# A change to a kernel

A Trainium2 kernel in raw Bass. Each change is traced through the code before it is run; then its result is given, and at the end why.

## The inputs

From the reference program:

~~~python
kernel_name = 'mk_prb_d2_jaxref_r8_b1c2cc'
~~~

The reference program's inputs, by name, type and shape:

~~~text
L0_attn_x: float32 [8, 256, 256]
L0_attn_W: float32 [256, 256]
L0_attn_lam_logit: float32 [4]
L0_attn_eta: float32 [4]
L0_attn_gamma: float32 [256]
L0_attn_beta: float32 [256]
L0_ffn_Wg: float32 [8, 256, 256]
L0_ffn_Wu: float32 [8, 256, 256]
L0_ffn_Wd: float32 [8, 256, 256]
L0_ffn_Ga: float32 [2, 256, 64]
L0_ffn_Gb: float32 [2, 64, 256]
L0_ffn_Ua: float32 [2, 256, 64]
L0_ffn_Ub: float32 [2, 64, 256]
L0_ffn_Da: float32 [2, 256, 64]
L0_ffn_Db: float32 [2, 64, 256]
L0_ffn_Wr: float32 [256, 8]
L0_ffn_temperature: float32 [1]
L1_attn_Wr: float32 [256, 256]
L1_attn_Wk: float32 [256, 256]
L1_attn_Wv: float32 [256, 256]
L1_attn_Wo: float32 [256, 256]
L1_attn_decay: float32 [256]
L1_attn_gn_weight: float32 [256]
L1_attn_gn_bias: float32 [256]
L1_ffn_gate_w: float32 [8, 256]
L1_ffn_expert_w: float32 [8, 256, 256]
L1_ffn_expert_b: float32 [8, 256]
~~~

## The kernel

This version passes the check below. Parts that the changes do not touch are left out, as marked.

~~~python
import math
from contextlib import ExitStack
import numpy as np
import concourse.bass as bass
from concourse import mybir
from concourse.alu_op_type import AluOpType as ALU
F32 = mybir.dt.float32
F32R = mybir.dt.float32r
I32 = mybir.dt.int32
U32 = mybir.dt.uint32
ACT = mybir.ActivationFunctionType
AX = mybir.AxisListType
P = 128
BATCH, TIME, D = 8, 256, 256
E = 8
RANK = 64
LORA = 6
KC = D // P
GB = 2
# ... lines 20 to 26 stand in the diff
BIAS_ROWS = (0, 32, 64)
BIAS_K = 96
LN_EPS = 1e-5
GN_EPS = 1e-5
CENTER = 1.0 / math.e
LOWER = 0.5 - math.log(4.0 / 3.0)
LOWER_LOGIT = math.log(LOWER / (1.0 - LOWER))
ORDER = (2, 3, 4, 5, 6, 7, 0, 1)
# ... lines 35 to 41 stand in the diff
MATS = len(NAMES)
WHOLE = slice(0, TILES)
HALVES = (slice(0, TILES // 2), slice(TILES // 2, TILES))
LORA_NAMES = ("gate0", "up0", "gate1", "up1", "down0", "down1")
# ... lines 46 to 56 left out
        self.eng, self.sem, self.count = eng, sem, 0
# ... lines 58 to 61 left out
def build(nc, x, weights, lora_gu, lora_down, small, bias, gamma_row, beta_row, out):
    ctx = ExitStack()
    with ctx:
        def sb(name, shape, dt=F32):
            return ctx.enter_context(nc.sbuf_tensor(name, shape, dt))
        def sem(name):
            return ctx.enter_context(nc.semaphore(name))
        w_hi = sb("w_hi", [P, MATS, KC, D], F32R)
        w_lo_at = nc.sbuf_base
        w_lo = sb("w_lo", [P, MATS, KC, D], F32R)
        w_raw = nc.alloc_sbuf_tensor_at("w_raw", [P, MATS, KC * D], F32, offset=w_lo_at)
        routers = sb("routers", [P, 2, KC, 2, E], F32R)
        toep_hi = sb("toep_hi", [P, TIME], F32R)
        toep_lo = sb("toep_lo", [P, TIME], F32R)
        gamma = sb("gamma", [P, D])
        beta = sb("beta", [P, D])
        carry_gain = sb("carry_gain", [P, KC, TIME])
# ... lines 79 to 87 left out
        bias_w = sb("bias_w", [BIAS_K, D], F32R)
        bias_raw = sb("bias_raw", [P, D])
        mean_w = bias_raw[:, 0:P]
        xres = sb("xres", [P, TILES, D])
        ln = sb("ln", [P, TILES, D])
        xT_hi = sb("xT_hi", [P, KC, GT], F32R)
        xT_lo = sb("xT_lo", [P, KC, GT], F32R)
        y_at = nc.sbuf_base
        sb("y_area", [P, 2, KC, GT])
        yT_hi = nc.alloc_sbuf_tensor_at("yT_hi", [P, KC, GT], F32R, offset=y_at)
        yT_lo = nc.alloc_sbuf_tensor_at("yT_lo", [P, KC, GT], F32R, offset=y_at + KC * GT * 4)
        gu_factors = nc.alloc_sbuf_tensor_at("gu_factors", [P, 4, D], F32, offset=y_at)
        down_factors = nc.alloc_sbuf_tensor_at("down_factors", [RANK, 4, D], F32, offset=y_at + 4 * D * 4)
        scan_part = nc.alloc_sbuf_tensor_at("scan_part", [P, TILES, D], F32, offset=y_at)
        z_hi = yT_hi[:, :, :].rearrange("p k (b d) -> p k b d", b=GB)
        z_lo = yT_lo[:, :, :].rearrange("p k (b d) -> p k b d", b=GB)
        mid_at = nc.sbuf_base
        mid = sb("mid", [P, KC, GT])
        mid_hi = sb("mid_hi", [P, 2, KC, GT], F32R)
        mid_lo = sb("mid_lo", [P, 2, KC, GT], F32R)
        acc = sb("acc", [P, TILES, D])
# ... lines 109 to 120 left out
        stats1 = sb("stats1", [P, TILES, 6])
# ... lines 122 to 144 left out
        weight0 = sb("weight0", [P, TILES, E])
# ... lines 146 to 151 left out
        G0, U0, G1, U1, D0, D1, M0, M1 = [
            ctx.enter_context(nc.psum_tensor(n, [P, 512], F32))
            for n in ("G0", "U0", "G1", "U1", "D0", "D1", "M0", "M1")]
        GU = [G0, U0, G1, U1]
        DN = [D0, D1]
        MT = [M0, M1]
# ... lines 158 to 203 left out
        scan_added = sem("scan_added")
# ... lines 205 to 207 left out
        silu_ready = sem("silu_ready")
        mid_ready = sem("mid_ready")
        mid_hi_ready = sem("mid_hi_ready")
        mid_lo_ready = sem("mid_lo_ready")
        down_ps = sem("down_ps")
        down_added = sem("down_added")
# ... lines 214 to 217 left out
        logit1_ps = sem("logit1_ps")
# ... lines 219 to 231 left out
        att_hi_ready = sem("att_hi_ready")
        att_lo_ready = sem("att_lo_ready")
        y_ps = sem("y_ps")
# ... lines 235 to 240 stand in the diff
            return tile[:, WHERE[name], k, cols]
        def load_x(eng, g, half):
# ... lines 243 to 248 stand in the diff
        @block.sync
        def _(sp):
            def load_chunk(c):
                first, end = CHUNKS[c]
                sp.dma_start(w_raw[:, first:end, :], weights[:, first:end, :]).then_inc(chunk_loaded[c], 16)
            def load_gu(e):
                rows = slice(e * RANK, (e + 1) * RANK)
# ... lines 256 to 281 left out
        def _(pool):
# ... lines 283 to 290 left out
            nc.gpsimd.affine_select(out=carry_gain[:, 0, :], in_=carry_gain[:, 0, :],
                                    compare_op=ALU.not_equal, fill=1.0, base=0, pattern=[[-1, TIME]],
                                    channel_multiplier=1).then_inc(const_made, 1)
            def add_beta(g):
                pool.wait_ge(xn_ready, at(g, 2, 2))
                pool.wait_ge(xn_act_ready, at(g, 2, 2))
                for t in range(TILES):
                    last = nc.gpsimd.tensor_tensor(xres[:, t, :], xres[:, t, :], beta[:, :], ALU.add)
                last.then_inc(beta_added, 1)
            def split_low(first, end):
                for n in range(first, end):
                    pool.wait_ge(high_ready, n + 1)
                    flat = w_lo[:, n, :, :].rearrange("p k d -> p (k d)")
                    nc.gpsimd.tensor_tensor(flat, w_raw[:, n, :],
                                            w_hi[:, n, :, :].rearrange("p k d -> p (k d)").bitcast(F32),
# ... lines 306 to 311 left out
            pool.wait_ge(mid_ready, at(0, 2 * E, 2 * 1 + 2))
# ... lines 313 to 315 left out
            pool.wait_ge(mid_ready, at(0, 2 * E, 2 * 4 + 1))
# ... lines 317 to 327 left out
            def scan_add(g):
                pool.wait_ge(gamma_loaded, 16)
                for t in range(TILES):
# ... lines 331 to 337 stand in the diff
                        .then_inc(scan_added, 1)
            def att_low(g):
                for c in range(KC):
                    pool.wait_ge(att_hi_ready, at(g, KC, c + 1))
# ... lines 342 to 350 stand in the diff
                    pool.wait_ge(gain_ready, 1)
                    split_low(34, 36)
                    add_beta(1)
# ... lines 354 to 356 left out
        def _(pe):
# ... lines 358 to 363 left out
            def passes(out_ap, pairs, first=True, last=True):
                n = 0
                for a_hi, a_lo, b_hi, b_lo in pairs:
                    for a, b in ((a_hi, b_hi), (a_hi, b_lo), (a_lo, b_hi)):
                        ins = nc.tensor.matmul(out_ap, a, b, start=(first and n == 0),
                                               stop=(last and n == 3 * len(pairs) - 1))
                        n += 1
                return ins
            def lora(i):
                src, row = LORA_FACTORS[i]
                a, b = src[row:row + RANK, 2 * (i % 2), :], src[row:row + RANK, 2 * (i % 2) + 1, :]
                for k in range(KC):
                    ins = nc.tensor.matmul(LORA_PS[i][:, k * D:(k + 1) * D], a[:, k * P:(k + 1) * P], b,
                                           start=True, stop=True)
                ins.then_inc(lora_ps, 1)
            def transpose_x(g):
                for k in range(KC):
                    for t in range(TILES):
                        if k == 0:
                            if t < 2:
                                pe.wait_ge(xn_ready, at(g, 2, t + 1))
                            else:
                                pe.wait_ge(xn_act_ready, at(g, 2, t - 1))
# ... lines 387 to 400 stand in the diff
                    for half in range(2):
                        cols = slice((2 * b + half) * P, (2 * b + half + 1) * P)
                        ins = passes(MT[b][:, half * D:(half + 1) * D],
                                     [(xT_hi[:, k, cols], xT_lo[:, k, cols], w_at(w_hi, "mix", k),
                                       w_at(w_lo, "mix", k)) for k in range(KC)])
                    ins.then_inc(z_ps, 1)
            def scan(g):
                pe.wait_ge(z_lo_ready, at(g, GB, GB))
                now = (toep_hi[:, 0:P], toep_lo[:, 0:P])
                before = (toep_hi[:, P:TIME], toep_lo[:, P:TIME])
                passes(M0[:, :], [(*now, yT_hi[:, 0, :], yT_lo[:, 0, :])]).then_inc(h_ps, 1)
                passes(M1[:, :], [(*before, yT_hi[:, 0, :], yT_lo[:, 0, :]),
                                  (*now, yT_hi[:, 1, :], yT_lo[:, 1, :])]).then_inc(h_ps, 1)
            def first_gate_up():
                for up in range(2):
                    n = WHERE[NAMES[up]]
                    cols = slice(0, P)
                    for k in range(KC):
                        pe.wait_ge(high_ready, n + 1)
                        pe.wait_ge(xT_hi_ready, k + 1)
                        nc.tensor.matmul(GU[up][:, :], w_hi[:, n, k, cols], xT_hi[:, k, :], start=k == 0, stop=False)
                    for k in range(KC):
                        pe.wait_ge(vector_low_ready, n + 1)
                        nc.tensor.matmul(GU[up][:, :], w_lo[:, n, k, cols], xT_hi[:, k, :], start=False, stop=False)
                    for k in range(KC):
                        pe.wait_ge(xT_lo_ready, k + 1)
                        ins = nc.tensor.matmul(GU[up][:, :], w_hi[:, n, k, cols], xT_lo[:, k, :], start=False,
                                               stop=k == KC - 1)
                    ins.then_inc(gu_ps, 1)
            def gate_up(g, e, chunks=range(KC)):
                for q in [2 * c + up for c in chunks for up in range(2)]:
                    c, up = q // 2, q % 2
                    if e:
                        pe.wait_ge(mid_ready if up else silu_ready, at(g, 2 * E, 2 * (e - 1) + c + 1))
                    name = f"{'up' if up else 'gate'}{ORDER[e]}"
                    if c == 0:
                        need(name)
                    passes(GU[q][:, :], [(w_at(w_hi, name, k, slice(c * P, (c + 1) * P)),
                                          w_at(w_lo, name, k, slice(c * P, (c + 1) * P)),
                                          xT_hi[:, k, :], xT_lo[:, k, :]) for k in range(KC)])\
                        .then_inc(gu_ps, 1)
            def down(g, e):
                need(f"down{ORDER[e]}")
                pe.wait_ge(mid_lo_ready, at(g, 2 * E, 2 * e + 2))
                for t in range(TILES):
                    if t % 2 == 0 and e:
                        pe.wait_ge(down_added, at(g, 2 * E, 2 * (e - 1) + t // 2 + 1))
                    cols = slice(t * P, (t + 1) * P)
                    ins = passes(DN[t // 2][:, (t % 2) * D:(t % 2 + 1) * D],
                                 [(mid_hi[:, e % 2, k, cols], mid_lo[:, e % 2, k, cols],
# ... lines 451 to 456 stand in the diff
                    for k in range(KC):
                        ins = nc.tensor.transpose(MT[k][:, t * P:(t + 1) * P], ln[:, t, k * P:(k + 1) * P],
# ... lines 459 to 467 stand in the diff
                    if c == 0:
                        need(name)
                    passes(bank[:, cols], [(w_at(w_hi, name, k, slice(c * P, (c + 1) * P)),
                                            w_at(w_lo, name, k, slice(c * P, (c + 1) * P)),
                                            yT_hi[:, k, cols], yT_lo[:, k, cols]) for k in range(KC)])\
                        .then_inc(rkv_ps, 1)
            def expert_pair(g, job):
# ... lines 475 to 478 left out
                bank = (GU + MT)[job % 6]
# ... lines 480 to 485 left out
                cols = slice(t * P, (t + 1) * P)
                first = WHERE[f"expert{2 * pair}"]
                passes(bank[:, :].rearrange("p (e d) -> p e d", e=2),
                       [(yT_hi[:, k, cols], yT_lo[:, k, cols],
                         w_hi[:, first:first + 2, k, :], w_lo[:, first:first + 2, k, :]) for k in range(KC)])\
# ... lines 491 to 502 left out
            def project_o(g):
# ... lines 504 to 507 left out
                for t in range(TILES):
                    cols = slice(t * P, (t + 1) * P)
                    o = DN[t // 2][:, (t % 2) * D:(t % 2 + 1) * D]
                    nc.tensor.matmul(o, gatesT[:, cols], bias_w[:, :], start=True, stop=False)
                    ins = passes(o, [(att_hi[:, k, cols], att_lo[:, k, cols], w_at(w_hi, "o", k),
                                      w_at(w_lo, "o", k)) for k in range(KC)], first=False)
# ... lines 514 to 516 left out
            for _ in range(WARMUPS):
                nc.tensor.matmul(D1[:, :], xT_lo[:, 0, 0:P], xT_lo[:, 0, :], start=True, stop=True)
            pe.wait_ge(const_made, 5)
            transpose_x(0)
            first_gate_up()
            gate_up(0, 0, [1])
# ... lines 523 to 531 stand in the diff
                        pe.wait_ge(lora_gu_loaded[0], 16)
                        for i in (0, 1):
                            lora(i)
                    if g == 0 and e == 3:
# ... lines 536 to 541 left out
                        pe.wait_ge(lora_down_loaded, 16)
                        for i in (4, 5):
                            lora(i)
                    if e == 1:
# ... lines 546 to 561 stand in the diff
                    router(D0, 0, xT_hi, xT_lo, logit0_ps)
                    transpose_y(g)
                    gate_up(nxt, 0, [1])
                    logits(g)
                    pe.wait_ge(silu_ready, at(nxt, 2 * E, 2))
                    pe.wait_ge(mid_ready, at(nxt, 2 * E, 2))
                    pe.wait_ge(logit0_ready, at(nxt, 1, 1))
                    pe.wait_ge(down_added, at(g, 2 * E, 2 * E))
# ... lines 570 to 586 stand in the diff
                        transpose_gates(g)
                    if job == 5:
                        moments(g, 0)
# ... lines 590 to 597 left out
        def _(act):
            def copy(o, i):
                return nc.scalar.activation(o, i, ACT.Copy)
# ... lines 601 to 603 left out
            def high(n):
# ... lines 605 to 608 left out
                copy(w_hi[:, n, :, :].rearrange("p k d -> p (k d)"), w_raw[:, n, :]).then_inc(high_ready, 1)
            def x_high(g):
                for k in range(KC):
                    act.wait_ge(xT_ps, at(g, KC, k + 1))
                    copy(xT_hi[:, k, :], MT[k][:, :]).then_inc(xT_hi_ready, 1)
            def z_high(g):
                for b in range(GB):
                    act.wait_ge(z_ps, at(g, GB, b + 1))
                    copy(z_hi[:, :, b, :], halves_of(MT[b])).then_inc(z_hi_ready, 1)
            def silu(g, e, c, mid_used=True):
                act.wait_ge(gu_ps, at(g, 4 * E, 4 * e + 2 * c + 1))
                if mid_used:
                    act.wait_ge(mid_lo_ready, at(g, 2 * E, 2 * (e - 1) + c + 1 if e else 0))
                nc.scalar.activation(mid[:, c, :], GU[2 * c][:, :], ACT.Silu).then_inc(silu_ready, 1)
# ... lines 623 to 628 stand in the diff
            def route_exp(g):
                act.wait_ge(route_dve, at(g, 1, 1))
                nc.scalar.activation(th_e[:, 0, :, :], dist[:, :, :], ACT.Tanh, scale=-1.0 / (2 * 0.1))\
# ... lines 632 to 634 left out
            def scan_norm(g):
                act.wait_ge(scan_stats_ready, at(g, 1, 1))
                for t in range(TILES):
                    nc.scalar.activation(scan_part[:, t, :], MT[t % 2][:, (t // 2) * D:(t // 2 + 1) * D],
# ... lines 639 to 646 left out
            nc.scalar.activation(shift0[:, 0:1], temp, ACT.Silu).then_inc(table_loaded, 1)
# ... lines 648 to 655 left out
            silu(0, 0, 0, mid_used=False)
            high(4)
            silu(0, 0, 1, mid_used=False)
# ... lines 659 to 665 left out
            silu(0, 1, 1)
            for c in range(KC):
                mid_high(0, 1, c)
# ... lines 669 to 684 stand in the diff
                            high(n)
                    if e == 2 and nxt is not None:
# ... lines 687 to 692 stand in the diff
                for part, tiles in enumerate([WHOLE] if nxt is not None else HALVES):
                    cols = slice(tiles.start * P, tiles.stop * P)
                    for k in range(KC):
                        act.wait_ge(yT_ps, at(g, KC, KC * part + k + 1))
                        copy(yT_hi[:, k, cols], MT[k][:, cols]).then_inc(yT_hi_ready, 1)
                if nxt is not None:
                    mid_high(nxt, 0, 0)
                    route_start(nxt)
                    silu(nxt, 0, 1)
# ... lines 702 to 708 stand in the diff
                    act.wait_ge(gap_ready, at(g, 1, 1))
                    nc.scalar.activation(th1[:, :], gap[:, :], ACT.Tanh, scale=0.5).then_inc(th1_ready, 1)
                if nxt is not None:
                    tanh_r(0, at(nxt, 2 * E, 1))
                    tanh_gap()
                    route_exp(nxt)
# ... lines 715 to 721 stand in the diff
                act.wait_ge(gain_ready, at(g, 1, 1))
                for c in range(KC):
                    for b in range(GB):
# ... lines 725 to 727 left out
                for c in range(KC):
                    act.wait_ge(normed, at(g, 4, GB * (c + 1)))
                    copy(att_hi[:, c, :], ln[:, 2 * c:2 * c + 2, :].rearrange("p b t -> p (b t)"))\
                        .then_inc(att_hi_ready, 1)
            for g in range(GROUPS):
                group(g, g + 1 if g < GROUPS - 1 else None, split_weights=g == 0)
        @block.vector
        def _(dve):
# ... lines 736 to 742 left out
            def rsqrt(link, y, var, eps, n):
                w, t, q = [newton[:, i, 0:n] for i in range(3)]
                link(v.tensor_scalar(w, var, eps, None, ALU.add))
                link(v.tensor_scalar(y.bitcast(I32), w.bitcast(I32), -0.5, float(0x5F3759DF), ALU.mult, ALU.add))
                link(v.tensor_tensor(t, y, w, ALU.mult))
                link(v.tensor_tensor(t, t, y, ALU.mult))
                link(v.scalar_tensor_tensor(q, t, -10.0 / 3.0, t, ALU.add, ALU.mult))
                link(v.scalar_tensor_tensor(y, q, 5.0, y, ALU.add, ALU.mult))
                link(v.tensor_tensor(t, y, w, ALU.mult))
                link(v.scalar_tensor_tensor(q, t, -0.5 * 0.375 ** 3, y, ALU.mult, ALU.mult))
                link(v.scalar_tensor_tensor(y, q, 1.5 * 0.375, y, ALU.add, ALU.mult))
            def norm_stats(link, tiles, stats, mv, rstd):
                for t in range(TILES):
                    ins = v.bn_stats(stats[:, t, :], tiles[t])
                norm_end(link, ins, stats, mv, rstd)
            def norm_end(link, last_stats, stats, mv, rstd, tiles=WHOLE):
                link(last_stats)
                carry_wait()
                for t in range(tiles.start, tiles.stop):
                    ins = v.bn_aggr(mv[:, t, :], stats[:, t, :])
                link(ins)
                rsqrt(link, rstd[:, tiles], mv[:, tiles, 1], LN_EPS, tiles.stop - tiles.start)
            def low(o, i, hi):
                return v.tensor_tensor(o, i, hi.bitcast(F32), ALU.subtract)
            def x_stats(g):
                for t in range(TILES):
                    if t % 2 == 0:
                        dve.wait_ge(x_loaded[t // 2], at(g, 16, 16))
                    ins = v.bn_stats(stats0[:, t, :], xres[:, t, :])
# ... lines 772 to 781 left out
            def x_low(g):
                for k in range(KC):
                    dve.wait_ge(xT_hi_ready, at(g, KC, k + 1))
                    low(xT_lo[:, k, :], MT[k][:, :], xT_hi[:, k, :]).then_inc(xT_lo_ready, 1)
            def z_low(g):
                for b in range(GB):
                    dve.wait_ge(z_hi_ready, at(g, GB, b + 1))
                    low(z_lo[:, :, b, :], halves_of(MT[b]), z_hi[:, :, b, :]).then_inc(z_lo_ready, 1)
# ... lines 790 to 810 left out
            def route_start(g, bank=D0):
                dve.wait_ge(logit0_ps, at(g, 1, 1))
                front(v.tensor_scalar(halves[:, :, :, :].rearrange("p t a e -> p (t a e)"),
                                      bank[:, 0:TILES * 2 * E], inv_temp[:, 0:1], None, ALU.mult))
                v.tensor_tensor(logit0[:, :, :], halves[:, :, 0, :], halves[:, :, 1, :], ALU.add)\
# ... lines 816 to 820 left out
            def route_middle(g):
                dve.wait_ge(route_act, at(g, 3, 1))
                front(v.tensor_scalar(dist[:, :, :], th0[:, :, :], 0.5, 0.5 - CENTER, ALU.mult, ALU.add))
# ... lines 824 to 826 left out
            def route_best(g):
                dve.wait_ge(route_act, at(g, 3, 3))
                front(v.tensor_scalar(den_e[:, :, :, :], th_e[:, :, :, :], -1.0, 1.0, ALU.mult, ALU.add))
                front(v.reciprocal(den_e[:, :, :, :], den_e[:, :, :, :]))
                front(v.scalar_tensor_tensor(th_e[:, :, :, :].rearrange("p a t e -> p (a t e)"),
                                             th_e[:, :, :, :].rearrange("p a t e -> p (a t e)"), 1.0,
                                             den_e[:, :, :, :].rearrange("p a t e -> p (a t e)"),
                                             ALU.add, ALU.mult))
                front(v.tensor_tensor(w, w, zone[:, :, :], ALU.mult))
                front(v.tensor_reduce(none_in[:, :], w, AX.X, ALU.add))
                front(v.tensor_scalar(none_in[:, :], none_in[:, :], 1e-8, None, ALU.is_lt))
                top_two(front, fall)
            def route_end(g):
                front(v.tensor_tensor(zone[:, :, :], picked[:, :, 0, :], picked[:, :, 1, :], ALU.add))
                front(v.tensor_tensor(fall, fall, zone[:, :, :], ALU.mult))
                def norm(row):
                    front(v.tensor_reduce(sums[:, :], row, AX.X, ALU.add))
# ... lines 844 to 848 left out
                front(v.tensor_scalar(none_in[:, :], none_in[:, :], -1.0, 1.0, ALU.mult, ALU.add))
                front(v.tensor_tensor(w, w, per_tile(none_in[:, :]), ALU.mult))
                front(v.tensor_tensor(w, w, fall, ALU.add))
                norm(w)
                ins = v.tensor_tensor(weight0[:, :, :], w, per_tile(sums[:, :]), ALU.mult)
# ... lines 854 to 858 left out
            def mid_mul(g, e, chunks=range(KC)):
                for c in chunks:
                    dve.wait_ge(silu_ready, at(g, 2 * E, 2 * e + c + 1))
                    dve.wait_ge(gu_ps, at(g, 4 * E, 4 * e + 2 * c + 2))
                    v.tensor_tensor(mid[:, c, :], mid[:, c, :], GU[2 * c + 1][:, :], ALU.mult)\
                        .then_inc(mid_ready, 1)
            def mid_low(g, e, chunks=range(KC)):
                for c in chunks:
                    dve.wait_ge(mid_hi_ready, at(g, 2 * E, 2 * e + c + 1))
                    low(mid_lo[:, e % 2, c, :], mid[:, c, :], mid_hi[:, e % 2, c, :]).then_inc(mid_lo_ready, 1)
            def down_add(g, e, halves=range(2)):
                if e == 0:
                    dve.wait_ge(beta_added, at(g, 1, 1))
                for t in [2 * h + i for h in halves for i in range(2)]:
                    if t % 2 == 0:
                        dve.wait_ge(down_ps, at(g, 2 * E, 2 * e + t // 2 + 1))
                    ins = v.scalar_tensor_tensor(acc[:, t, :], DN[t // 2][:, (t % 2) * D:(t % 2 + 1) * D],
                                                 weight0[:, t, ORDER[e]:ORDER[e] + 1],
                                                 (acc if e else xres)[:, t, :],
# ... lines 878 to 883 stand in the diff
                for t in (2 * h, 2 * h + 1):
                    ins = v.bn_stats(stats1[:, t, :], acc[:, t, :])
                return ins
            def y_norm(g, last_stats, tiles=WHOLE):
                norm_end(back, last_stats, stats1, mv1, rstd1, tiles)
                for t in range(tiles.start, tiles.stop):
                    v.tensor_scalar(ln[:, t, :], acc[:, t, :], mv1[:, t, 0:1], rstd1[:, t:t + 1],
                                    ALU.subtract, ALU.mult).then_inc(yn_ready, 1)
            def y_low(g, part=0, tiles=WHOLE):
                cols = slice(tiles.start * P, tiles.stop * P)
                for k in range(KC):
                    dve.wait_ge(yT_hi_ready, at(g, KC, KC * part + k + 1))
                    low(yT_lo[:, k, cols], MT[k][:, cols], yT_hi[:, k, cols]).then_inc(yT_lo_ready, 1)
            def gates_start(g):
                dve.wait_ge(logit1_ps, at(g, 1, 1))
                back(v.tensor_copy(halves[:, :, :, :].rearrange("p t a e -> p (t a e)"), M1[:, 0:TILES * 2 * E]))
                v.tensor_tensor(logit1[:, :, :], halves[:, :, 0, :], halves[:, :, 1, :], ALU.add)\
# ... lines 901 to 904 left out
            def gates_end(g):
                dve.wait_ge(th1_ready, at(g, 1, 1))
                v.tensor_scalar(top_w[:, :, 0], th1[:, :], 0.5, 0.5, ALU.mult, ALU.add)
                back(v.tensor_scalar(top_w[:, :, 1], th1[:, :], -0.5, 0.5, ALU.mult, ALU.add))
                back(v.tensor_tensor(picked[:, :, :, :], picked[:, :, :, :],
                                     top_w[:, :, :].unsqueeze(3).broadcast_to([P, TILES, 2, E]), ALU.mult))
                back(v.tensor_tensor(gates[:, :, :], picked[:, :, 0, :], picked[:, :, 1, :], ALU.add))
            def spread_gates(g):
                back(v.memset(gates_wide, 0.0))
                parts = gates_wide.rearrange("p t (n c) -> p t n c", n=len(BIAS_ROWS))[:, :, :, 0:E]
                for n in range(3):
                    ins = v.tensor_copy(parts[:, :, n, :].bitcast(F32R), gates[:, :, :])
                back(ins)
                low(parts[:, :, 2, :].bitcast(F32R), gates[:, :, :], parts[:, :, 2, :].bitcast(F32R))\
                    .then_inc(gates_ready, 1)
            def attention(g, c, parts=1):
                dve.wait_ge(rkv_ps, at(g, 6, 6 * (parts - 1) + 3 * c + 2))
                back(v.tensor_tensor(att[:, c, :, :], GU[2 * c + 1][:, :].rearrange("p (b t) -> p b t", b=GB),
                                     carry_gain[:, c, :].unsqueeze(1).broadcast_to([P, GB, TIME]), ALU.mult))
                dve.wait_ge(rkv_ps, at(g, 6, 6 * (parts - 1) + 3 * c + 3))
                back(v.tensor_tensor(att[:, c, :, :], att[:, c, :, :],
                                     DN[c][:, :].rearrange("p (b t) -> p b t", b=GB), ALU.mult))
                for b in range(GB):
                    ins = v.tensor_tensor_scan(att[:, c, b, :], decay[:, c:c + 1].broadcast_to([P, TIME]),
                                               att[:, c, b, :], 0.0, ALU.mult, ALU.add)
                back(ins)
                dve.wait_ge(r_ready, at(g, KC, c + 1))
                v.scalar_tensor_tensor(ln[:, 2 * c:2 * c + 2, :].rearrange("p b t -> p (b t)"), mid[:, c, :], 1.0,
                                       ln[:, 2 * c:2 * c + 2, :].rearrange("p b t -> p (b t)"),
                                       ALU.add, ALU.mult).then_inc(att_out, 1)
                dve.wait_ge(att_out, at(g, KC, c + 1))
                for b in range(GB):
                    ins = v.bn_stats(stats_g[:, b, 6 * c:6 * c + 6], att[:, c, b, :])
# ... lines 938 to 943 left out
            def moments_middle(g):
# ... lines 945 to 948 left out
                v.tensor_tensor(spread_g[:, :], spread_g[:, :], mv_g[:, :, 1], ALU.add)\
# ... lines 950 to 959 left out
            def pair_add(g, job):
                pair, t = job // TILES, job % TILES
                dve.wait_ge(y_ps, at(g, JOBS, job + 1))
                for i in range(2):
                    if i:
                        back(ins)
                    ins = v.scalar_tensor_tensor(acc[:, t, :], (GU + MT)[job % 6][:, i * D:(i + 1) * D],
                                                 gates[:, t, 2 * pair + i:2 * pair + i + 1], acc[:, t, :],
                                                 ALU.mult, ALU.add)
                ins.then_inc(y_added, 1)
            def result(g):
                dve.wait_ge(y_added, at(g, JOBS, JOBS))
                for t in range(TILES):
                    if t % 2 == 0:
                        dve.wait_ge(proj_ps, at(g, 2, t // 2 + 1))
                    v.tensor_tensor(ln[:, t, :], acc[:, t, :], DN[t // 2][:, (t % 2) * D:(t % 2 + 1) * D],
                                    ALU.add).then_inc(result_ready, 1)
            def make_scan_matrix(scans):
                if 0 in scans:
                    dve.wait_ge(lam_tanh, 1)
                    dve.wait_ge(const_made, 5)
                    setup(v.tensor_scalar(lam[:, 0, :], lam[:, 0, :], 0.5, 0.5, ALU.mult, ALU.add))
                unit, run = carry_gain[:, 0, :], carry_gain[:, 1, :]
                for k in scans:
                    setup(v.tensor_tensor_scan(run, lam[:, 0, k:k + 1].broadcast_to([P, TIME]), unit, 0.0,
                                               ALU.mult, ALU.add))
                    setup(v.scalar_tensor_tensor(gamma[:, :], run, lam[:, 1, k:k + 1],
                                                 gamma[:, :] if k else unit, ALU.mult, ALU.add))
                if SCANS - 1 in scans:
                    setup(v.tensor_copy(toep_hi[:, :], gamma[:, :]))
                    low(toep_lo[:, :], gamma[:, :], toep_hi[:, :]).then_inc(toep_made, 1)
            def make_carry_gain(c):
                if c == 0:
                    dve.wait_ge(toep_made, 1)
                    dve.wait_ge(decay_tanh, 1)
                    setup(v.tensor_scalar(decay, decay, 0.5, 0.5, ALU.mult, ALU.add))
                    setup(v.tensor_scalar(decay, decay, 1e-7, None, ALU.max))
                p = carry_gain[:, c, :]
                d = decay[:, c:c + 1].broadcast_to([P, TIME - 1])
                setup(v.memset(p[:, 0:1], 1.0))
                setup(v.tensor_tensor_scan(p[:, 1:TIME], d, d, 1.0, ALU.mult, ALU.min))
                setup(v.tensor_scalar(p, p, 1e10, 1.0, ALU.mult, ALU.min))
            def split_routers():
                dve.wait_ge(small_loaded, 16)
                setup(v.reciprocal(inv_temp[:, :], temp))
                hi, lo = [routers[:, :, :, part, :].rearrange("p n k e -> p (n k) e") for part in range(2)]
                setup(v.tensor_copy(hi, router_raw))
                low(lo, router_raw, hi).then_inc(routers_ready, 1)
            def add_lora(i):
# ... lines 1009 to 1011 left out
                v.tensor_tensor(w_raw[:, n, :], w_raw[:, n, :], LORA_PS[i][:, :], ALU.add).then_inc(lora_added, 1)
            def vector_low(n):
                dve.wait_ge(high_ready, n + 1)
                low(w_lo[:, n, :, :].rearrange("p k d -> p (k d)"), w_raw[:, n, :],
                    w_hi[:, n, :, :].rearrange("p k d -> p (k d)")).then_inc(vector_low_ready, 1)
            v.memset(xT_lo[:, 0, :].bitcast(F32), 0.0).then_inc(warm_made, 1)
# ... lines 1018 to 1024 left out
            mid_low(0, 0)
            route_start(0, M0)
            mid_mul(0, 1, [0])
            route_middle(0)
# ... lines 1029 to 1035 stand in the diff
                            add_lora(2 * e - 6)
                            add_lora(2 * e - 5)
# ... lines 1038 to 1070 stand in the diff
                    y_norm(g, y_add(g, 1))
                    mid_mul(nxt, 0, [0])
                    y_low(g)
# ... lines 1074 to 1077 left out
                if nxt is not None:
# ... lines 1079 to 1083 left out
                else:
                    attention(g, 0, parts=2)
                    gates_start(g)
                    attention(g, 1, parts=2)
# ... lines 1088 to 1096 left out
                if nxt is not None:
# ... lines 1098 to 1101 left out
def kernel(L0_attn_x, L0_attn_W, L0_attn_lam_logit, L0_attn_eta, L0_attn_gamma, L0_attn_beta, L0_ffn_Wg,
# ... lines 1103 to 1110 left out
    for e in range(E):
        mats[f"gate{e}"], mats[f"up{e}"], mats[f"down{e}"] = a(L0_ffn_Wg)[e], a(L0_ffn_Wu)[e], a(L0_ffn_Wd)[e]
        mats[f"expert{e}"] = a(L1_ffn_expert_w)[e]
    weights = np.ascontiguousarray(
        np.stack([mats[n] for n in NAMES]).reshape(MATS, KC, P, D).transpose(2, 0, 1, 3).reshape(P, MATS, KC * D))
# ... lines 1116 to 1120 left out
    router = np.stack([a(L0_ffn_Wr).reshape(KC, P, E), a(L1_ffn_gate_w).T.reshape(KC, P, E)]).transpose(2, 0, 1, 3)
# ... lines 1122 to 1125 left out
    small = np.concatenate([router.reshape(P, -1), np.broadcast_to(rows, (P, rows.size)), channel.reshape(P, -1)],
                           axis=1)
    arrays = {
        "x": a(L0_attn_x).reshape(BATCH * TIME, D),
# ... lines 1130 to 1134 left out
        "gamma_row": a(L0_attn_gamma).reshape(1, D),
# ... lines 1136 to 1145 left out
~~~

## The check

Each version is built for the chip and then run in the instruction-level simulator with its race detector on. The run must end, and the outputs must be finite and agree with the reference within bounds. A version can fail by a data race, a semaphore race, a deadlock, NaN or inf, wrong values, a read of memory that it has not written, or a refusal by the build. The simulator fills memory that was never written with NaN and refuses most reads of bytes that still belong to an earlier tile. The race detector takes semaphore waits and drains, with what follows from them, as order. Queue order serves between TensorE's matmuls and transposes, except in the row-tile case below; on another engine it does not order a compute instruction's write after an earlier compute instruction's read, whatever the distance. It also counts as data races, when nothing orders them, two engines on one PSUM bank and 32-partition quadrant, reads included; two matmuls from different row tiles of one tiling mode into one bank and quadrant; and two Pool instructions in which different Q7 cores both read or both write the same 16 partitions, the cores being counted from each operand's start partition. A wait on an engine's compute instruction covers its earlier compute instructions. Most reads of SBUF or PSUM bytes last written under another tensor's name are refused, padding included.

## Change 1, to the kernel above

~~~diff
--- before.py
+++ after.py
@@ -20,7 +20,9 @@
 GT = GB * TIME
 TILES = GT // P
 GROUPS = BATCH // GB
-SCAN_STEP = 5
+SCAN_AT = (5, 3, 3, 3)
+NORM_AT = (4, 5, 5, 5)
+UNITS = {(6, 0): 0, (7, 0): 1, (6, 1): 2, (7, 1): 3}
 SCANS = 4
 PAIRS = E // 2
 JOBS = PAIRS * TILES
@@ -35,7 +37,7 @@
 NAMES = [f"gate{ORDER[0]}", f"up{ORDER[0]}"]
 for _s in range(1, E):
     NAMES += [f"gate{ORDER[_s]}", f"up{ORDER[_s]}", f"down{ORDER[_s - 1]}"]
-    if _s == SCAN_STEP:
+    if _s == SCAN_AT[0]:
         NAMES += ["mix"]
 NAMES += [f"down{ORDER[E - 1]}", "r", "k", "v"] + [f"expert{_e}" for _e in range(E)] + ["o"]
 WHERE = {name: n for n, name in enumerate(NAMES)}
@@ -235,6 +237,13 @@
         y_added = sem("y_added")
         proj_ps = sem("proj_ps")
         result_ready = sem("result_ready")
+        half_gu_ps = sem("half_gu_ps")
+        half_silu_ready = sem("half_silu_ready")
+        half_mid_ready = sem("half_mid_ready")
+        half_mid_hi_ready = sem("half_mid_hi_ready")
+        half_mid_lo_ready = sem("half_mid_lo_ready")
+        half_down_ps = sem("half_down_ps")
+        half_down_added = sem("half_down_added")
         def at(g, per, n):
             return g * per + n
         def w_at(tile, name, k, cols=slice(0, D)):
@@ -243,6 +252,8 @@
             rows = x[bass.ds(g * GT + half * 2 * P, 2 * P), :]
             eng.dma_start(xres[:, 2 * half:2 * half + 2, :], rows.rearrange("(t p) d -> p t d", p=P))\
                 .then_inc(x_loaded[half], 16)
+        def half_cols(h):
+            return slice(h * TIME, (h + 1) * TIME)
         def halves_of(bank):
             return bank[:, :].rearrange("p (n d) -> p n d", n=2)
         block = ctx.enter_context(nc.Block())
@@ -331,7 +342,7 @@
                     pool.wait_ge(scan_normed, at(g, TILES, t + 1))
                     nc.gpsimd.tensor_tensor(scan_part[:, t, :], scan_part[:, t, :], gamma[:, :], ALU.mult)\
                         .then_inc(scan_scaled, 1)
-                pool.wait_ge(down_added, at(g, 2 * E, 2 * SCAN_STEP + 2))
+                pool.wait_ge(down_added, at(g, 2 * E, 2 * (SCAN_AT[g] + (g > 0)) + 2))
                 for t in range(TILES):
                     pool.wait_ge(scan_scaled, at(g, TILES, t + 1))
                     nc.gpsimd.tensor_tensor(acc[:, t, :], acc[:, t, :], scan_part[:, t, :], ALU.add)\
@@ -342,9 +353,9 @@
                     nc.gpsimd.tensor_tensor(att_lo[:, c, :], ln[:, 2 * c:2 * c + 2, :].rearrange("p b t -> p (b t)"),
                                             att_hi[:, c, :].bitcast(F32), ALU.subtract).then_inc(att_lo_ready, 1)
             for g in range(GROUPS):
+                scan_add(g)
                 if 0 < g < GROUPS - 1:
                     add_beta(g + 1)
-                scan_add(g)
                 if g == 0:
                     pool.wait_ge(yn_ready, TILES)
                     split_low(30, 32)
@@ -387,14 +398,15 @@
                         ins = nc.tensor.transpose(MT[k][:, t * P:(t + 1) * P], ln[:, t, k * P:(k + 1) * P],
                                                   ident[:, :])
                     ins.then_inc(xT_ps, 1)
-            def router(bank, layer, hi, lo, done):
-                for t in range(TILES):
+            def router(bank, layer, hi, lo, done, tiles=WHOLE):
+                for t in range(tiles.start, tiles.stop):
                     cols = slice(t * P, (t + 1) * P)
                     for n, (part, k) in enumerate([(part, k) for part in (hi, lo) for k in range(KC)]):
                         ins = nc.tensor.matmul(bank[:, t * 2 * E:(t + 1) * 2 * E], part[:, k, cols],
                                                routers[:, layer, k, :, :].rearrange("p a e -> p (a e)"),
                                                start=n == 0, stop=n == 2 * KC - 1)
-                ins.then_inc(done, 1)
+                if tiles.stop == TILES:
+                    ins.then_inc(done, 1)
             def scan_input(g):
                 need("mix")
                 for b in range(GB):
@@ -451,6 +463,32 @@
                                    w_at(w_hi, f"down{ORDER[e]}", k), w_at(w_lo, f"down{ORDER[e]}", k)) for k in range(KC)])
                     if t % 2:
                         ins.then_inc(down_ps, 1)
+            def gate_up_half(g, e, h, chunks=range(KC)):
+                cols = half_cols(h)
+                for c in chunks:
+                    for up in range(2):
+                        if UNITS[e, h] == 0:
+                            pe.wait_ge(mid_ready if up else silu_ready, at(g, 2 * E, 2 * (e - 1) + c + 1))
+                        else:
+                            pe.wait_ge(half_mid_ready if up else half_silu_ready, 2 * (UNITS[e, h] - 1) + c + 1)
+                        name = f"{'up' if up else 'gate'}{ORDER[e]}"
+                        passes(GU[2 * c + up][:, cols], [(w_at(w_hi, name, k, slice(c * P, (c + 1) * P)),
+                                                          w_at(w_lo, name, k, slice(c * P, (c + 1) * P)),
+                                                          xT_hi[:, k, cols], xT_lo[:, k, cols]) for k in range(KC)])\
+                            .then_inc(half_gu_ps, 1)
+            def down_half(g, e, h):
+                pe.wait_ge(half_mid_lo_ready, 2 * UNITS[e, h] + 2)
+                if e == 6:
+                    pe.wait_ge(down_added, at(g, 2 * E, 2 * (e - 1) + h + 1))
+                else:
+                    pe.wait_ge(half_down_added, UNITS[e - 1, h] + 1)
+                for i in range(2):
+                    cols = slice((2 * h + i) * P, (2 * h + i + 1) * P)
+                    ins = passes(DN[h][:, i * D:(i + 1) * D],
+                                 [(mid_hi[:, e % 2, k, cols], mid_lo[:, e % 2, k, cols],
+                                   w_at(w_hi, f"down{ORDER[e]}", k), w_at(w_lo, f"down{ORDER[e]}", k))
+                                  for k in range(KC)])
+                ins.then_inc(half_down_ps, 1)
             def transpose_y(g, tiles=WHOLE):
                 for t in range(tiles.start, tiles.stop):
                     pe.wait_ge(yn_ready, at(g, TILES, t + 1))
@@ -459,9 +497,9 @@
                                                   ident[:, :])
                         if t == tiles.stop - 1:
                             ins.then_inc(yT_ps, 1)
-            def logits(g, parts=1):
+            def logits(g, parts=1, tiles=WHOLE):
                 pe.wait_ge(yT_lo_ready, at(g, KC, KC * parts))
-                router(M1, 1, yT_hi, yT_lo, logit1_ps)
+                router(M1, 1, yT_hi, yT_lo, logit1_ps, tiles)
             def project_rkv(g, c, tiles=WHOLE):
                 cols = slice(tiles.start * P, tiles.stop * P)
                 for name, bank in (("r", GU[2 * c]), ("k", GU[2 * c + 1]), ("v", DN[c])):
@@ -523,9 +561,9 @@
             pe.wait_ge(routers_ready, 1)
             router(M0, 0, xT_hi, xT_lo, logit0_ps)
             def group(g, nxt):
-                for e in range(1, E):
+                for e in range(1, E if nxt is not None else 6):
                     gate_up(g, e)
-                    if e == SCAN_STEP + 1:
+                    if e == SCAN_AT[g] + 1:
                         scan(g)
                     if g == 0 and e == 2:
                         pe.wait_ge(logit0_ready, 1)
@@ -546,16 +584,16 @@
                         pe.wait_ge(logit0_ready, at(g, 1, 1))
                         pe.wait_ge(result_ready, at(g, TILES, 0) + TILES)
                     down(g, e - 1)
-                    if e == SCAN_STEP:
+                    if e == SCAN_AT[g]:
                         pe.wait_ge(lora_added, LORA)
                         scan_input(g)
                     if e == E - 1 and nxt is not None:
                         pe.wait_ge(scan_normed, at(g, TILES, TILES))
                         transpose_x(nxt)
-                down(g, E - 1)
-                pe.wait_ge(silu_ready, at(g, 2 * E, 2 * E))
-                pe.wait_ge(mid_ready, at(g, 2 * E, 2 * E))
                 if nxt is not None:
+                    down(g, E - 1)
+                    pe.wait_ge(silu_ready, at(g, 2 * E, 2 * E))
+                    pe.wait_ge(mid_ready, at(g, 2 * E, 2 * E))
                     pe.wait_ge(xT_lo_ready, at(nxt, KC, KC))
                     gate_up(nxt, 0, [0])
                     pe.wait_ge(down_added, at(g, 2 * E, 2 * E - 1))
@@ -570,17 +608,31 @@
                     for c in range(KC):
                         project_rkv(g, c)
                 else:
+                    gate_up_half(g, 6, 0)
+                    down(g, 5)
+                    gate_up_half(g, 7, 0)
+                    down_half(g, 6, 0)
+                    gate_up_half(g, 6, 1, [0])
+                    down_half(g, 7, 0)
+                    gate_up_half(g, 6, 1, [1])
+                    gate_up_half(g, 7, 1)
+                    down_half(g, 6, 1)
                     pe.wait_ge(scan_normed, at(g, TILES, TILES))
                     transpose_y(g, HALVES[0])
+                    down_half(g, 7, 1)
                     pe.wait_ge(yT_lo_ready, at(g, KC, KC))
-                    pe.wait_ge(down_added, at(g, 2 * E, 2 * E))
+                    pe.wait_ge(half_silu_ready, 2 * UNITS[7, 1] + 2)
+                    pe.wait_ge(half_mid_ready, 2 * UNITS[7, 1] + 2)
+                    pe.wait_ge(half_down_added, UNITS[7, 0] + 1)
                     project_rkv(g, 0, HALVES[0])
+                    pe.wait_ge(half_down_added, UNITS[7, 1] + 1)
+                    project_rkv(g, 1, HALVES[0])
+                    logits(g, 1, HALVES[0])
                     transpose_y(g, HALVES[1])
-                    project_rkv(g, 1, HALVES[0])
                     pe.wait_ge(yT_lo_ready, at(g, KC, 2 * KC))
                     project_rkv(g, 0, HALVES[1])
-                    logits(g, parts=2)
                     project_rkv(g, 1, HALVES[1])
+                    logits(g, 2, HALVES[1])
                 for job in range(JOBS):
                     expert_pair(g, job)
                     if job == 4:
@@ -623,6 +675,18 @@
             def mid_high(g, e, c):
                 act.wait_ge(mid_ready, at(g, 2 * E, 2 * e + c + 1))
                 copy(mid_hi[:, e % 2, c, :], mid[:, c, :]).then_inc(mid_hi_ready, 1)
+            def silu_half(g, e, h, c):
+                cols = half_cols(h)
+                act.wait_ge(half_gu_ps, 4 * UNITS[e, h] + 2 * c + 1)
+                if e == 6:
+                    act.wait_ge(mid_lo_ready, at(g, 2 * E, 2 * (e - 1) + c + 1))
+                else:
+                    act.wait_ge(half_mid_lo_ready, 2 * UNITS[e - 1, h] + c + 1)
+                nc.scalar.activation(mid[:, c, cols], GU[2 * c][:, cols], ACT.Silu).then_inc(half_silu_ready, 1)
+            def mid_high_half(g, e, h, c):
+                cols = half_cols(h)
+                act.wait_ge(half_mid_ready, 2 * UNITS[e, h] + c + 1)
+                copy(mid_hi[:, e % 2, c, cols], mid[:, c, cols]).then_inc(half_mid_hi_ready, 1)
             def route_start(g):
                 act.wait_ge(logit0_ready, at(g, 1, 1))
                 nc.scalar.activation(th0[:, :, :], logit0[:, :, :], ACT.Tanh, scale=0.5).then_inc(route_act, 1)
@@ -669,16 +733,16 @@
             for n in range(7, 10):
                 high(n)
             def group(g, nxt, split_weights=False):
-                for e in range(2 if split_weights else 1, E):
-                    if e == SCAN_STEP + 2:
+                for e in range(2 if split_weights else 1, E if nxt is not None else 6):
+                    if e == SCAN_AT[g] + 2:
                         scan_norm(g)
                     silu(g, e, 0)
                     silu(g, e, 1)
                     for c in range(KC):
                         mid_high(g, e, c)
-                    if e == SCAN_STEP and nxt is not None:
+                    if e == NORM_AT[g] + 1 and nxt is not None:
                         x_norm(nxt)
-                    if e == SCAN_STEP:
+                    if e == SCAN_AT[g]:
                         z_high(g)
                     if split_weights:
                         for n in range(HIGH_BY[e - 1], HIGH_BY[e]):
@@ -687,6 +751,13 @@
                         act.wait_ge(down_added, at(g, 2 * E, 2))
                         for half in range(2):
                             load_x(act, nxt, half)
+                if nxt is None:
+                    for h in range(2):
+                        for e in (6, 7):
+                            for c in range(KC):
+                                silu_half(g, e, h, c)
+                            for c in range(KC):
+                                mid_high_half(g, e, h, c)
                 if nxt is not None:
                     x_high(nxt)
                     silu(nxt, 0, 0)
@@ -702,7 +773,7 @@
                     mid_high(nxt, 0, 1)
                 def tanh_r(c, mid_used, parts=1):
                     act.wait_ge(rkv_ps, at(g, 6, 3 * c + 1 + 6 * (parts - 1)))
-                    act.wait_ge(mid_lo_ready, mid_used)
+                    act.wait_ge(mid_lo_ready if parts == 1 else half_mid_lo_ready, mid_used)
                     nc.scalar.activation(mid[:, c, :], GU[2 * c][:, :], ACT.Tanh, scale=0.5)\
                         .then_inc(r_ready, 1)
                 def tanh_gap():
@@ -715,7 +786,7 @@
                     tanh_r(1, at(nxt, 2 * E, 2))
                 else:
                     for c in range(KC):
-                        tanh_r(c, at(g, 2 * E, 2 * E), parts=2)
+                        tanh_r(c, 2 * UNITS[7, 1] + 2, parts=2)
                     tanh_gap()
                 act.wait_ge(gatesT_ps, at(g, 1, 1))
                 copy(gatesT[:, :], D0[0:BIAS_K, :]).then_inc(gatesT_ready, 1)
@@ -878,6 +949,35 @@
                                                  ALU.mult, ALU.add)
                     if t % 2:
                         ins.then_inc(down_added, 1)
+            def mid_mul_half(g, e, h, c):
+                cols = half_cols(h)
+                dve.wait_ge(half_silu_ready, 2 * UNITS[e, h] + c + 1)
+                dve.wait_ge(half_gu_ps, 4 * UNITS[e, h] + 2 * c + 2)
+                v.tensor_tensor(mid[:, c, cols], mid[:, c, cols], GU[2 * c + 1][:, cols], ALU.mult)\
+                    .then_inc(half_mid_ready, 1)
+            def mid_low_half(g, e, h):
+                cols = half_cols(h)
+                for c in range(KC):
+                    dve.wait_ge(half_mid_hi_ready, 2 * UNITS[e, h] + c + 1)
+                    low(mid_lo[:, e % 2, c, cols], mid[:, c, cols], mid_hi[:, e % 2, c, cols])\
+                        .then_inc(half_mid_lo_ready, 1)
+            def down_add_half(g, e, h):
+                dve.wait_ge(half_down_ps, UNITS[e, h] + 1)
+                if e == 6:
+                    dve.wait_ge(down_added, at(g, 2 * E, 2 * (e - 1) + h + 1))
+                else:
+                    dve.wait_ge(half_down_added, UNITS[e - 1, h] + 1)
+                for i in range(2):
+                    t = 2 * h + i
+                    ins = v.scalar_tensor_tensor(acc[:, t, :], DN[h][:, i * D:(i + 1) * D],
+                                                 weight0[:, t, ORDER[e]:ORDER[e] + 1], acc[:, t, :],
+                                                 ALU.mult, ALU.add)
+                ins.then_inc(half_down_added, 1)
+            def y_stats_half(g, h):
+                dve.wait_ge(half_down_added, UNITS[7, h] + 1)
+                for t in (2 * h, 2 * h + 1):
+                    ins = v.bn_stats(stats1[:, t, :], acc[:, t, :])
+                return ins
             def y_add(g, h):
                 down_add(g, E - 1, [h])
                 dve.wait_ge(down_added, at(g, 2 * E, 2 * (E - 1) + h + 1))
@@ -1029,7 +1129,7 @@
             route_best(0)
             mid_mul(0, 1, [1])
             def group(g, nxt, first=False):
-                for e in range(1, E):
+                for e in range(1, E if nxt is not None else 6):
                     if not (first and e == 1):
                         mid_mul(g, e, [0])
                         if first and e in (3, 4, 5):
@@ -1038,33 +1138,50 @@
                         if first and e in (6, 7):
                             vector_low(VECTOR_LOW[2 * e - 10])
                             vector_low(VECTOR_LOW[2 * e - 9])
-                        if e == SCAN_STEP - 1 and nxt is not None:
+                        if e == NORM_AT[g] and nxt is not None:
                             dve.wait_ge(stored, at(g, 16 * TILES, 16 * TILES))
                             stats = x_stats(nxt)
                         mid_mul(g, e, [1])
                     mid_low(g, e)
                     if e == 1:
                         route_end(g)
-                    if e == SCAN_STEP + 1:
+                    if e == SCAN_AT[g] + 1:
                         scan_stats(g)
-                    if e == E - 1:
+                    if e == SCAN_AT[g] + (3 if g else 2):
                         dve.wait_ge(scan_added, at(g, TILES, TILES))
                     down_add(g, e - 1)
-                    if e == SCAN_STEP - 1 and nxt is not None:
+                    if e == NORM_AT[g] and nxt is not None:
                         x_norm(nxt, stats)
-                    if e == SCAN_STEP:
+                    if e == SCAN_AT[g]:
                         z_low(g)
                     if first and e in (3, 5):
                         make_carry_gain((e - 3) // 2)
                 if nxt is not None:
                     x_low(nxt)
                 if nxt is None:
-                    stats = y_add(g, 0)
+                    for c in range(KC):
+                        mid_mul_half(g, 6, 0, c)
+                    mid_low_half(g, 6, 0)
+                    dve.wait_ge(scan_added, at(g, TILES, TILES))
+                    down_add(g, 5)
+                    for c in range(KC):
+                        mid_mul_half(g, 7, 0, c)
+                    mid_low_half(g, 7, 0)
+                    down_add_half(g, 6, 0)
+                    mid_mul_half(g, 6, 1, 0)
+                    down_add_half(g, 7, 0)
+                    stats = y_stats_half(g, 0)
+                    mid_mul_half(g, 6, 1, 1)
+                    mid_low_half(g, 6, 1)
                     dve.wait_ge(stored, at(g, 16 * TILES, 16 * TILES))
                     y_norm(g, stats, HALVES[0])
-                    stats = y_add(g, 1)
+                    for c in range(KC):
+                        mid_mul_half(g, 7, 1, c)
+                    mid_low_half(g, 7, 1)
+                    down_add_half(g, 6, 1)
                     y_low(g, 0, HALVES[0])
-                    y_norm(g, stats, HALVES[1])
+                    down_add_half(g, 7, 1)
+                    y_norm(g, y_stats_half(g, 1), HALVES[1])
                     y_low(g, 1, HALVES[1])
                 else:
                     y_add(g, 0)
~~~

### Trace

1. Hunks in order.
- `SCAN_AT=(5,3,3,3)`, `NORM_AT=(4,5,5,5)` and `UNITS` replace `SCAN_STEP`. `NAMES` still places "mix" at step 5.
- Seven `half_*` semaphores and `half_cols` are added.
- Pool: the `down_added` target in `scan_add` changes, and `scan_add(g)` moves ahead of `add_beta(g+1)`.
- PE: `router` and `logits` take tile ranges. `gate_up_half` and `down_half` are new (GU banks, D0, D1). The scan moves. The last group's tail is rewritten.
- ACT: `silu_half` and `mid_high_half` are new (`mid`, `mid_hi`, G0, G1). `scan_norm`, `x_norm` and `z_high` move. `tanh_r` changes its wait.
- DVE: the half helpers are new (`mid`, `mid_lo`, `acc`, `stats1`, U0, U1, D0, D1). `x_stats`, `x_norm`, `scan_stats`, `z_low` and the `scan_added` wait move. The last tail is rewritten.

2. Is `acc` ordered between Pool and DVE?
- g=0: the target is 2·5+2=12 and DVE waits `scan_added` at e=7, as before.
- g=1: the target is 16+2·4+2=26, the end of `down_add(1,4)`, issued at DVE e=5. DVE waits `scan_added` at e=6, ahead of `down_add(1,5)`. Pool's add lies between the two.
- Until that wait passes, `down_added` stays at 26, so a single increment meets Pool's wait.
- g=3: the target is 58. The loop ends at e=5, and the explicit `dve.wait_ge(scan_added, ...)` precedes `down_add(g, 5)`.

3. Does the earlier scan close a cycle for g=1?
- PE issues `scan_input` after `down(1,2)` at e=3. ACT `z_high` and DVE `z_low` follow at their e=3.
- PE issues `scan` after `gate_up(1,4)`. DVE `scan_stats` runs at e=4 after `mid_low(1,4)`.
- ACT `scan_norm` runs at the head of e=5. `mid_high(1,4)` is already issued, so DVE reaches `scan_stats`.
- Pool's `scan_add(1)` then needs `down_add(1,4)`. That needs `silu(1,5,·)`, which comes after `scan_norm` and waits on nothing from Pool.
- `add_beta(2)` needs DVE `x_norm` at e=5 and ACT `x_norm` at e=6. In the old Pool order, `scan_add(1)` would wait behind `add_beta(2)`. The reordering removes that dependence, and no cycle forms in the printed lines.

4. Do the moved writes hit the previous group's data?
- `scan_input(g)` writes M0 and M1 after `down(g,0)`, which sits behind `pe.wait_ge(result_ready, ...)` at e=1. `result` first waits for all `y_added`, so the `pair_add` reads of MT are finished.
- `z_hi` overwrites `yT_hi`. It waits `z_ps`, a PE increment later than the previous group's `expert_pair` matmuls, which covers them.
- The body of ACT `x_norm` is left out. It now runs one step after DVE's `x_norm` in every group, as 5 followed 4 before.

5. Counts on the half semaphores.
- PE issues (6,0), (7,0), (6,1)c0, (6,1)c1, (7,1), which is units 0 to 3. `half_gu_ps` runs 1 to 16, with gate at 4u+2c+1 and up at 4u+2c+2, matching `silu_half` and `mid_mul_half`.
- ACT's order h, then e, gives the same unit order.
- `down_half` and `down_add_half` both run units 0, 1, 2, 3.
- DVE's `mid_low_half` follows the same order, reaching 8.

6. Bank conflicts on GU.
- Unit 0 waits `silu_ready` or `mid_ready` at 48+10+c+1, which is expert 5's read of that bank.
- Unit u waits `2*(u-1)+c+1` on `half_silu_ready` or `half_mid_ready`, the previous reader of the same bank, whichever columns it used. The Trainium skill's page PSUM — Partial Sum Buffer warns that disjoint columns of one bank still collide. These waits are per bank, so that case is covered.
- `project_rkv(3,0,HALVES[0])` writes G0, U0 and D0 behind `half_silu_ready`≥8, `half_mid_ready`≥8 and `half_down_added`≥2.

7. Banks D0 and D1.
- `down_half(6,h)` waits `down_added` 59+h, from `down_add(3,5)`. `down_half(7,h)` waits for unit (6,h).
- `project_rkv(3,1,·)` writes D1 after `half_down_added`≥4.
- `first_mm` clears bits rather than data, and each accumulation group is complete before the next starts.

8. Write-after-read on `mid`, `mid_hi` and `mid_lo`.
- `silu_half(6,h,c)` waits `mid_lo_ready` 59+c. `silu_half(7,h,c)` waits for the same columns' `mid_low_half(6,h)`. That DVE wait follows `half_mid_hi_ready`, so ACT's copy is covered too.
- `mid_hi[:,0]` for expert 6 was last read by `down(3,4)`, which is issued before unit 0's `half_gu_ps`.
- `mid_hi[:,1]` for (7,0) was read by `down(3,5)`, which is issued before `gate_up_half(7,0)`.
- `mid_lo` inherits both orders through `half_mid_hi_ready`.
- `tanh_r` waits `half_mid_lo_ready`≥8, the last read of `mid`.

9. Deadlock in the tail, run by hand.
- `down(3,5)` needs `mid_lo_ready` 60, from the loop.
- `down_half(6,0)` needs `half_mid_lo_ready` 2 and `down_added` 59. Neither needs later PE work.
- (6,1)c0 needs `half_mid_ready` 3. `down_half(7,0)` needs `half_mid_lo_ready` 4 and `half_down_added` 1. DVE produces these before `mid_mul_half(6,1,0)`.
- (7,1) needs `half_mid_ready` 5 and 6. DVE reaches them after `down_add_half(7,0)`, whose PE producer is already issued.
- `transpose_y(HALVES[0])` needs `yn_ready` 13 and 14 from `y_norm`, ahead of `mid_mul_half(7,1)`.
- ACT's yT copies come after all half units, and those units need `half_mid_ready` 7 and 8.
- `down_half(7,1)` needs `half_down_added` 3, which precedes `y_low` on DVE.
- Every wait is met.

10. The split `logits` on M1.
- `logits(g,1,HALVES[0])` writes M1 columns 0:32 (tiles 0 and 1, 16 columns each). The reads of transposed part 0, columns 0:256, ended at `yT_lo_ready`≥8.
- `transpose_y(HALVES[1])` then writes columns 256:512, which are disjoint from the logits. ACT and DVE read them, and no PE write to M1 follows until `yT_lo_ready`≥10.
- `logits(g,2,HALVES[1])` waits at(3,2,4)=10 and writes columns 32:64. It alone increments `logit1_ps`, since `tiles.stop == TILES`, which keeps one increment per group.
- `gates_start` reads columns 0:64, all written by then. The transposes only alter bits on finished groups.
- `rkv_ps` still counts c0 at 25 to 27 and c1 at 28 to 30 for the second half. `attention(3,0,parts=2)` waits 26 and 27 and runs before `gates_start`, with PE free to reach `logits`.

11. Aliases in the y area.
- `yT_hi` copies overwrite `scan_part`. They follow `yT_ps`, then `yn_ready`, then DVE's `scan_added` wait, so Pool's reads are done.
- Each read of yT half columns follows a write under that name.
- `y_norm(HALVES[1])` writes `ln` tiles 2 and 3, after the `stored` wait issued earlier on DVE.
- `y_stats_half` reads `acc` behind its own `half_down_added` wait.
- `stats1` halves are disjoint. The `back` chain body is left out.

12. Removed waits. The old tail's `silu_ready` and `mid_ready` waits at 64 and the `down_added` wait at 64 have half counterparts (steps 6 and 7). The `gate_up_half` calls omit `need`. They run only in group 3, and group 0's `gate_up` and `down` already took those waits on PE. The waits inside `expert_pair`, `project_o` and `scan_stats` are left out, so any use there of the old totals cannot be judged.

13. Weighing. No printed line gives a certain fault. The riskiest new access is Pool's add into `acc` between `down_add(g,4)` and `down_add(g,5)`. It is closed by the `down_added` target of 26, 42 or 58 and by `dve.wait_ge(scan_added, at(g, TILES, TILES))`. Next comes the M1 sharing, closed by the `yT_lo_ready` wait at 10. The remaining risk lies in the left-out waits, as a race or a hang. The forecast is a pass.

Verdict before the run: it passes the check (chance of passing: 66 in 100).

### Result

The version passed the check. It also gave the right result on a Trainium2 chip.

## Why change 1 passed

A near version failed with a data race:

~~~text
PsumBankConflict: PSUM bank conflict (core 0): PE WRITE(G0) and the earlier Activation READ(G0) both use PSUM bank 0, partitions 0-31, and nothing orders them: the earlier instruction is Activation instruction #262 and engine PE is only synchronized with Activation instructions through #261.
Prior Instruction I-4065 : ACT Activation wait:S[half_mid_lo_ready]>=1 out=[dt.float32@mid_set:[[1024, 128], [1, 256]]] in=[dt.float32@G0_set:[[512, 128], [1, 256]], 0, 1, 0] func=ActivationFunctionType.Silu  update:S[half_silu_ready]++1
[cut]
~~~

From that version to this one:

~~~diff
--- before.py
+++ after.py
@@ -468,8 +468,8 @@
                 for c in chunks:
                     for up in range(2):
-                        if e == 6:
+                        if UNITS[e, h] == 0:
                             pe.wait_ge(mid_ready if up else silu_ready, at(g, 2 * E, 2 * (e - 1) + c + 1))
                         else:
-                            pe.wait_ge(half_mid_ready if up else half_silu_ready, 2 * UNITS[e - 1, h] + c + 1)
+                            pe.wait_ge(half_mid_ready if up else half_silu_ready, 2 * (UNITS[e, h] - 1) + c + 1)
                         name = f"{'up' if up else 'gate'}{ORDER[e]}"
                         passes(GU[2 * c + up][:, cols], [(w_at(w_hi, name, k, slice(c * P, (c + 1) * P)),
@@ -622,13 +622,13 @@
                     down_half(g, 7, 1)
                     pe.wait_ge(yT_lo_ready, at(g, KC, KC))
+                    pe.wait_ge(half_silu_ready, 2 * UNITS[7, 1] + 2)
+                    pe.wait_ge(half_mid_ready, 2 * UNITS[7, 1] + 2)
                     pe.wait_ge(half_down_added, UNITS[7, 0] + 1)
                     project_rkv(g, 0, HALVES[0])
                     pe.wait_ge(half_down_added, UNITS[7, 1] + 1)
                     project_rkv(g, 1, HALVES[0])
+                    logits(g, 1, HALVES[0])
                     transpose_y(g, HALVES[1])
-                    logits(g, 1, HALVES[0])
                     pe.wait_ge(yT_lo_ready, at(g, KC, 2 * KC))
-                    pe.wait_ge(half_silu_ready, 2 * UNITS[7, 1] + 2)
-                    pe.wait_ge(half_mid_ready, 2 * UNITS[7, 1] + 2)
                     project_rkv(g, 0, HALVES[1])
                     project_rkv(g, 1, HALVES[1])
~~~

The weak place is the gate and up banks in the last group's half units. PE runs units 0 to 3 as (6,0), (7,0), (6,1), (7,1), so both column halves take turns in G0, U0, G1 and U1. The message states the rule: two engines on one PSUM bank and partitions 0-31 need an order. The Trainium skill's page PSUM — Partial Sum Buffer agrees, and says that disjoint columns still collide.

The line `pe.wait_ge(half_mid_ready if up else half_silu_ready, 2 * (UNITS[e, h] - 1) + c + 1)` waits for the previous unit's reader, whichever half it read.

The near version chose the wait by `e == 6`. The first gate of unit 2 therefore waited only on `silu_ready` 59, which was long met. The prior instruction I-4065 waits `half_mid_lo_ready>=1` and reads 256 columns of G0, so it is `silu_half(3,7,0,0)`. The message does not name the PE write. It is likely the gate of `gate_up_half(g, 6, 1, [0])`, into columns 256:512. The wait before it, `half_mid_lo_ready` 2 in `down_half(6,0)`, covers ACT only through `mid_high_half(6,0,1)`, one instruction earlier, which fits #261 against #262. Here that write waits `half_silu_ready` 3.

The second hunk moves the `half_silu_ready` and `half_mid_ready` waits ahead of `project_rkv(g, 0, HALVES[0])`, where `down_half(g, 7, 1)` has already waited for `half_mid_lo_ready` 8, which implies both. It also moves `logits(g, 1, HALVES[0])` ahead of `transpose_y(g, HALVES[1])`, so that PE does not write M1 while ACT and DVE read the second transposed half. It was not run separately.

The trace in hindsight. Step 6 decided it. It found the wait `2*(u-1)+c+1` on the previous reader of the bank, whatever columns that reader used, and the near version lacked exactly that wait for unit 2. Step 13 ranked the `acc` add and the M1 sharing as riskier, but the failure came on G0. One detail of step 9 is false: `half_mid_ready` 5 comes from `mid_mul_half(g, 6, 1, 0)`, which DVE runs before `down_add_half(g, 7, 0)`; only 6 comes after it. The wait is still met, so the forecast does not change.

Steps 4, 11 and 12 rested on left-out lines: ACT `x_norm`, the `back` chain, and the waits inside `expert_pair`, `project_o` and `scan_stats`. The simulator pass settles these for the check: no race, hang or stale total was met. The chip run separately gave the right result.

To carry over. When PSUM bank users are split into column halves and interleaved, check each matmul's wait against the last reader of that bank in issue order, not the last reader of the same columns.
